# A change to a kernel

A Trainium2 kernel in Tile. Each change is traced through the code before it is run; then its result is given, and at the end why.

## The inputs

From the reference program:

~~~python
kernel_name = 'mk_gnn_preln_d1_gnn_r8_49c34e'
_drawn_inputs = setup_inputs
def setup_inputs(seed: int=0):
    np.random.seed(seed)
    _w = jnp.asarray
    def _rec_inputs():
        import jax
        import jax.numpy as jnp
        _gk = jax.random.key(seed)
        x = -0.000202 + 1 * jax.random.normal(jax.random.fold_in(_gk, 1), (12500, 128), jnp.float32)
        _s = jax.random.randint(jax.random.fold_in(_gk, 2), (200000,), 0, 12500, jnp.int32)
        _d = jax.random.randint(jax.random.fold_in(_gk, 3), (200000,), 0, 12500, jnp.int32)
        _loop = jnp.arange(12500, dtype=jnp.int32)
        src = jnp.concatenate([_s, _d, _loop])
        dst = jnp.concatenate([_d, _s, _loop])
        _o = jnp.argsort(dst, stable=True)
        src = src[_o]
        dst = dst[_o]
        edge_attr_64 = 0.000155561 + 1.00019 * jax.random.normal(jax.random.fold_in(_gk, 11), (412500, 64), jnp.float32)
        return (x, src, dst, edge_attr_64)
    x, src, dst, edge_attr_64 = _rec_inputs()
    def _L0_gnn_setup():
        import jax, jax.numpy as jnp
        import numpy as np
        N_NODES, N_EDGES = (6250, 75000)
        NODE_DIM, EDGE_DIM = (128, 64)
        H, HD = (4, 32)
        key = jax.random.key(seed)
        k = jax.random.split(key, 6)
        node_features = jax.random.normal(k[0], (N_NODES, NODE_DIM), jnp.float32)
        edge_indices = jax.random.randint(k[1], (2, N_EDGES), 0, N_NODES, jnp.int32)
        edge_features = jax.random.normal(k[2], (N_EDGES, EDGE_DIM), jnp.float32)
        W_node = jax.random.normal(k[3], (H * HD, NODE_DIM), jnp.float32) / np.sqrt(NODE_DIM).astype(np.float32)
        W_edge = jax.random.normal(k[4], (H * HD, EDGE_DIM), jnp.float32) / np.sqrt(EDGE_DIM).astype(np.float32)
        a = jax.random.normal(k[5], (H, 3 * HD), jnp.float32)
        return {'node_features': node_features, 'edge_indices': edge_indices, 'edge_features': edge_features, 'W_node': W_node, 'W_edge': W_edge, 'a': a}
    _L0_gnn_all = _L0_gnn_setup()
    _L0_gnn_in = {k: v for k, v in _L0_gnn_all.items() if k in ('W_node', 'W_edge', 'a')}
    del _L0_gnn_all
    return {'x': x, 'src': src, 'dst': dst, 'edge_attr_64': edge_attr_64, 'L0_gnn_W_node': _L0_gnn_in['W_node'], 'L0_gnn_W_edge': _L0_gnn_in['W_edge'], 'L0_gnn_a': _L0_gnn_in['a']}
def setup_inputs(seed=0):
    import zlib
    import numpy as np
    out = dict(_drawn_inputs(seed))
    spreads = {}
    factors = {}
    for name, (base, spread) in spreads.items():
        noise = np.random.default_rng([zlib.crc32(name.encode()), seed]).standard_normal(out[name].shape)
        drawn = base * np.exp(spread * noise) if base else spread * noise
        out[name] = jnp.asarray(drawn.astype(out[name].dtype))
    for name, factor in factors.items():
        out[name] = (out[name] * factor).astype(out[name].dtype)
    return out
~~~

## The kernel

This version passes the check below. Parts that the changes do not touch are left out, as marked.

~~~python
import itertools
from contextlib import ExitStack
import concourse.bass as bass
import concourse.tile as tile
from concourse import mybir
from concourse.bass import ds
from concourse.masks import make_identity
from concourse._compat import with_exitstack
F32 = mybir.dt.float32
BF16 = mybir.dt.bfloat16
I32 = mybir.dt.int32
AF = mybir.ActivationFunctionType
OP = mybir.AluOpType
AX = mybir.AxisListType
ENG = mybir.EngineType
P = 128
N = 12500
D = 128
E = 412500
K = 64
H = 4
HD = D // H
T = 7
CE = T * P
CT = 2 * T
NCH = -(-E // CE)
LAST = -(-(E - (NCH - 1) * CE) // P)
SB = 4
CB = 2 * SB
NBT = -(-NCH // CB)
NSC = NBT * SB
NC2 = NSC * 2
COLS = NSC * CT
HALF = 4 * P
MB = 2
MC = MB * CB
W = 32
NB = -(-N // P)
NQ = NB * (P // W)
GB = 7
XB = 9
XS = 3
FH = 2 * H
HB = HD + 1
ROW = FH + H * HB
R = CB * H
NQT = P // R
STOPS = (0, 18, 37)
AW = HD + 3
BUF = max(CE, MC * 2 * AW, CB * H * AW)
BANKS = 2
BIG = 2.0**100
EPS = 1e-5
def tiles_of(sc):
    return [T if c < NCH - 1 else max(LAST, 4) for c in (2 * sc, 2 * sc + 1) if c < NCH]
def filled(sc):
    return [T if c < NCH - 1 else LAST for c in (2 * sc, 2 * sc + 1) if c < NCH]
def parts():
    got, b0 = [], 0
    for n in [GB] * 13 + [3, NB - 13 * GB - 3]:
        last = (b0 + n) * P + 2 * W
        b = next((b for b in range(MB - 1, NBT, MB) if (b + 1) * CB * CE * N >= last * E), NBT - 1)
        got.append((b0, n, b if b0 + n < NB else NBT - 1))
        b0 += n
    return got
def groups_of(n):
    if n <= 4:
        return [(0, n, 0)]
    return [(0, 4, 0), (n - 4, 4, n - 4)]
@with_exitstack
def kernel_body(
# ... lines 72 to 82 left out
):
    nc = tc.nc
    NG = -(-NC2 // P)
    const = ctx.enter_context(tc.tile_pool(name="const", bufs=1))
    dram = ctx.enter_context(tc.tile_pool(name="dram", bufs=1, space=bass.MemoryType.DRAM))
    table = dram.tile([NB * P, ROW], F32, name="table")
    pens = dram.tile([NC2, CE + 1], F32, name="pens")
    ident = const.tile([P, P], F32, name="ident")
    make_identity(nc, ident)
    rsame = const.tile([P, W], F32, name="rsame")
    tsel = const.tile([P, P // W], F32, name="tsel")
    riota = const.tile([P, W], F32, name="riota")
    nc.gpsimd.iota(riota, pattern=[[1, W]], base=0, channel_multiplier=0,
                   allow_small_or_imprecise_dtypes=True)
    eps = const.tile([P, 1], F32, name="eps")
    nc.vector.memset(eps, EPS)
    rcol = const.tile([P, 1], F32, name="rcol")
    floor = const.tile([P, NC2], F32, name="floor")
    acc = const.tile([P, NQ, AW], F32, name="acc")
    lastm = const.tile([P, NC2, 2], F32, name="lastm")
    new = const.tile([P, NC2], F32, name="new")
    nid = const.tile([P, NC2 // 4], F32, name="nid")
    q0 = const.tile([1, NC2], I32, name="q0")
    least_i = const.tile([1, NC2], I32, name="least_i")
    wa3 = const.tile([P, SB, R], F32, name="wa3")
    tn = const.tile([P, NB, H], F32, name="tn")
    ext = const.tile([P, NG, 2], F32, name="ext")
    base = const.tile([1, NC2], F32, name="base")
    bad = const.tile([1, NC2], F32, name="bad")
    left_row = const.tile([1, NSC], F32, name="left_row")
    down = const.tile([1, NSC], F32, name="down")
    nc.gpsimd.iota(down, pattern=[[-1, NSC]], base=NSC, channel_multiplier=0,
                   allow_small_or_imprecise_dtypes=True)
    total = const.tile([1, 1], I32, name="total")
    twb = const.tile([P, 2, 2, R], F32, name="twb")
    nc.gpsimd.memset(twb, 0.0)
    gate = const.tile([P, 1], F32, name="gate")
    rhs_bufs = []
    for i in range(3):
        r = const.tile([P, T, H, AW], F32, name=f"rhs{i}")
        nc.gpsimd.memset(r[:, :, :, HD + 1:], 1.0)
        rhs_bufs.append(r)
    carry_m = const.tile([P, 1], F32, name="carry_m")
    nc.gpsimd.memset(carry_m, 0.0)
    carry = const.tile([P, AW - 1], F32, name="carry")
    nc.gpsimd.memset(carry, 0.0)
    indices = ctx.enter_context(tc.tile_pool(name="indices", bufs=3))
    def index(b):
        got = []
        for what, name in ((src, "src"), (dst, "dst")):
            t = indices.tile([P, SB * CT], I32, name=name)
            nc.sync.dma_start(t, what[:, b * SB * CT:(b + 1) * SB * CT])
            got.append(t)
        return got
    with (
        tc.manual_schedule(),
        tc.tile_pool(name="prep1", bufs=1) as p1,
        tc.tile_pool(name="prep2", bufs=2) as p2,
        tc.tile_pool(name="prep_ps", bufs=2, space=bass.MemoryType.PSUM) as pps,
    ):
        wn = p1.tile([P, D], F32, name="wn")
        nc.scalar.dma_start(wn, w_node)
        we = p1.tile([P, 2, K], F32, name="we")
        for s in range(2):
            nc.scalar.dma_start(we[:, s, :], w_edge)
        ac = p1.tile([P, 3], F32, name="ac")
        nc.scalar.dma_start(ac, a_col)
        dchs = []
        for g in range(NG):
            n = min(P, NC2 - g * P)
            dch = p1.tile([P, CE], I32, name=f"dch{g}")
            nc.scalar.dma_start(dch[:n, :], dstc[g * P:g * P + n, :])
            dchs.append(dch)
        pid = p1.tile([P, 1], I32, name="pid")
        nc.gpsimd.iota(pid, pattern=[[0, 1]], base=0, channel_multiplier=1)
        pr = p1.tile([P, 2], I32, name="pr")
        nc.vector.tensor_scalar(pr[:, 0:1], pid, W - 1, None, op0=OP.bitwise_and)
        nc.vector.tensor_scalar(pr[:, 1:2], pid, 5, None, op0=OP.arith_shift_right)
        prf = p1.tile([P, 2], F32, name="prf")
# ... lines 162 to 164 left out
        nc.vector.tensor_scalar(rsame, riota, rcol, None, op0=OP.is_equal)
        a_diag = p1.tile([P, 3, H], F32, name="a_diag")
        nc.vector.tensor_tensor(a_diag, ac[:, :, None].to_broadcast([P, 3, H]),
                                tsel[:, None, :].to_broadcast([P, 3, H]), op=OP.mult)
        wall = p1.tile([P, ROW], F32, name="wall")
        pw = pps.tile([P, D], F32, name="pw", bufs=1)
# ... lines 171 to 174 left out
        pa = pps.tile([P, FH], F32, name="pw", bufs=1)
        nc.tensor.matmul(pa, wn, a_diag[:, 0:2, :].rearrange("p j h -> p (j h)"), start=True, stop=True)
        nc.vector.tensor_copy(wall[:, :FH], pa)
        pe = pps.tile([P, H], F32, name="pw", bufs=1)
# ... lines 179 to 185 left out
        def extent(g):
            n = min(P, NC2 - g * P)
            dch = dchs[g]
            rise = p2.tile([P, CE - 1], I32, name="rise", bufs=NG)
            nc.gpsimd.tensor_tensor(rise[:n, :], dch[:n, 1:], dch[:n, :CE - 1], op=OP.subtract)
            pen = p2.tile([P, CE + 1], F32, name="pen", bufs=NG)
# ... lines 192 to 203 left out
        def load_rows(b0):
            n = min(XB, NB - b0)
            full = min(n, (N - b0 * P) // P)
            xg = p2.tile([P, XB, D], F32, name="xg", bufs=4)
            nc.sync.dma_start(xg[:, :full, :],
                              x[b0 * P:(b0 + full) * P, :].rearrange("(b p) d -> p b d", p=P))
            if full < n:
                nc.vector.memset(xg[:, full, :], 0.0)
                rest = N - (b0 + full) * P
                nc.sync.dma_start(xg[:rest, full, :], x[(b0 + full) * P:N, :])
            return b0, n, xg
        def split(b0, n, xg):
            rows = p2.tile([P, XB, ROW], F32, name="rows")
            for i0 in range(0, n, XS):
                u = Rows()
                u.b0, u.m = b0 + i0, min(XS, n - i0)
                u.x, u.rows = xg[:, i0:i0 + u.m, :], rows[:, i0:i0 + u.m, :]
                u.last = (b0, n, rows) if i0 + u.m == n else None
                yield u
        def all_rows():
            starts = list(range(0, NB, XB))
            loads = [load_rows(b0) for b0 in starts[:3]]
            for i in range(len(starts)):
                yield from split(*loads[i])
                if i + 3 < len(starts):
                    loads.append(load_rows(starts[i + 3]))
        def measure(u):
            u.mv = p2.tile([P, XS, 2], F32, name="mv", bufs=4)
            for i in range(u.m):
                stats = p2.tile([P, 6], F32, name="stats")
                nc.vector.bn_stats(stats, u.x[:, i, :])
                nc.vector.bn_aggr(u.mv[:, i, :], stats)
        def deviate(u):
            u.rstd = p2.tile([P, XS], F32, name="rstd", bufs=4)
            nc.scalar.activation(u.rstd[:, :u.m], u.mv[:, :u.m, 1], AF.Sqrt, bias=eps)
            nc.vector.reciprocal(u.rstd[:, :u.m], u.rstd[:, :u.m])
            u.shift = p2.tile([P, XS], F32, name="shift", bufs=4)
            nc.vector.scalar_tensor_tensor(u.shift[:, :u.m], u.mv[:, :u.m, 0], -1.0, u.rstd[:, :u.m],
                                           op0=OP.mult, op1=OP.mult)
        def normalize(u):
            u.hn = p2.tile([P, XS, D], F32, name="hn", bufs=3)
            for i in range(u.m):
                nc.scalar.activation(u.hn[:, i, :], u.x[:, i, :], AF.Relu, scale=u.rstd[:, i:i + 1],
                                     bias=u.shift[:, i:i + 1])
        def turn(u):
            pt = pps.tile([P, XS, P], F32, name="pt")
            for i in range(u.m):
                nc.tensor.transpose(pt[:, i, :], u.hn[:, i, :], ident)
            u.hT = p2.tile([P, XS, P], F32, name="hT", bufs=3)
            nc.vector.tensor_copy(u.hT[:, :u.m, :], pt[:, :u.m, :])
        def project(u):
            u.ph = pps.tile([P, XS, ROW], F32, name="ph")
            for i in range(u.m):
                nc.tensor.matmul(u.ph[:, i, :], u.hT[:, i, :], wall, start=True, stop=True)
        def keep_rows(u):
            nc.scalar.copy(u.rows, u.ph[:, :u.m, :])
            nc.vector.memset(u.rows[:, :, FH:].rearrange("p b (h k) -> p b h k", h=H)[:, :, :, HD], 1.0)
            nc.vector.tensor_copy(tn[:, u.b0:u.b0 + u.m, :], u.ph[:, :u.m, H:FH])
            if u.last:
                b0, n, rows = u.last
                nc.scalar.dma_start(table[b0 * P:(b0 + n) * P, :].rearrange("(b p) c -> p b c", p=P),
                                    rows[:, :n, :])
# ... lines 266 to 296 left out
        pb = [pps.tile([P, NC2], F32, name=f"pb{k}", bufs=1) for k in range(2)]
# ... lines 298 to 302 left out
        low = p1.tile([P, NC2], F32, name="low")
        nc.vector.tensor_copy(low, pb[0])
        top = p1.tile([P, NC2], F32, name="top")
        nc.vector.tensor_tensor_scan(top, low, low, 0.0, op0=OP.max, op1=OP.max)
        off = p1.tile([P, NC2], F32, name="off")
# ... lines 308 to 312 left out
        bi = p1.tile([P, NC2], I32, name="bi")
        nc.vector.tensor_copy(bi, top)
        nc.vector.tensor_copy(least_i, bi[0:1, :])
        bl = p1.tile([P, NC2], I32, name="bl")
        nc.vector.tensor_scalar(bl, bi, 5, None, op0=OP.arith_shift_right)
        nc.vector.tensor_copy(q0, bl[0:1, :])
        qn = p1.tile([P, NC2], F32, name="qn")
        nc.vector.tensor_copy(qn, bl)
        bm = p1.tile([P, NC2], F32, name="bm")
        nc.vector.tensor_scalar(bl, bi, W - 1, None, op0=OP.bitwise_and)
        nc.vector.tensor_copy(bm, bl)
        later = p1.tile([P, NC2], F32, name="later")
# ... lines 325 to 328 left out
        last = p1.tile([P, NC2], F32, name="last")
        nc.vector.memset(last, 1.0)
        nc.vector.tensor_copy(last[:, :NCH - 1], new[:, 1:NCH])
        nc.vector.tensor_scalar(new[:, 1:], new[:, 1:], -BIG, None, op0=OP.mult)
        nc.vector.tensor_tensor(lastm[:, :, 1], last, later, op=OP.mult)
        nc.vector.tensor_tensor(lastm[:, :, 0], last, lastm[:, :, 1], op=OP.subtract)
        for a in range(4):
            r = slice(a * W, (a + 1) * W)
            nc.vector.tensor_scalar(nid[r, :], top[r, :].rearrange("p (b a) -> p b a", a=4)[:, :, a], rcol[r, :],
                                    None, op0=OP.add)
    stack = ctx.enter_context(ExitStack())
    work = stack.enter_context(tc.tile_pool(name="work", bufs=1))
    ps = stack.enter_context(tc.tile_pool(name="ps", bufs=1, space=bass.MemoryType.PSUM))
    bank = ps.tile([P, 2 * T * R + W + GB * 4], F32, name="exr")
    exr = [bank[:, k * T * R:(k + 1) * T * R].rearrange("p (t r) -> p t r", t=T) for k in range(2)]
    rows_ps = bank[:, 2 * T * R:2 * T * R + W]
    em_ps = bank[:, 2 * T * R + W:]
    nc.scalar.copy(rows_ps, riota)
    class Batch:
        pass
    def load(s):
        c0 = s.b * CB
        s.eft = work.tile([P, SB, CE], F32, name="eft")
        nc.sync.dma_start(s.eft, ef[s.b * SB:(s.b + 1) * SB, :, :].rearrange("j p e -> p j e"))
        s.mem = work.tile([P, 2, CE], F32, name="mem")
        for k in range(2):
            rows = dstc[c0 + 4 * k:c0 + 4 * k + 4, :]
            nc.sync.dma_start(s.mem[:, k, :].bitcast(I32), rows[:, None, :].to_broadcast([4, W, CE]))
        _, at = nc.values_load_multi_w_load_instructions(
            least_i[0:1, c0:c0 + CB], engines=[ENG.SP], min_val=0, max_val=NB * P - W,
            skip_runtime_bounds_check_because="a dst is at most N, and N + W at most NB * P")
        for i, v in enumerate(at):
            r = (i % 4) * W
            nc.sync.dma_start(twb[r:r + W, s.b % 2, i // 4, i * H:(i + 1) * H], table[ds(v, W), H:FH])
        s.hs = work.tile([P, SB * CT, ROW], F32, name="hs", bufs=2)
        s.tiles = []
        for t in range(T):
            for sc in range(s.b * SB, (s.b + 1) * SB):
                held = filled(sc) + [0, 0]
                for c in range(2):
                    i = (sc - s.b * SB) * CT + c * T + t
                    if t < held[c]:
                        s.tiles.append(i)
                    else:
                        nc.vector.memset(s.hs[:, i, :], 0.0)
    def gather(s, stop, sums=None):
        if sums is not None:
            nc.gpsimd.tensor_copy(gate, sums)
        i0 = STOPS[stop]
        i1 = STOPS[stop + 1] if stop + 1 < len(STOPS) else len(s.tiles)
        for i in s.tiles[i0:i1]:
            nc.gpsimd.indirect_dma_start(
                out=s.hs[:, i, :], out_offset=None, in_=table[:, :],
                in_offset=bass.IndirectOffsetOnAxis(ap=s.src[:, i:i + 1], axis=0))
    def load_pen(s):
        s.pen = work.tile([R, CE + 1], F32, name="pen")
        rows = pens[s.b * CB:(s.b + 1) * CB, :]
        nc.sync.dma_start(s.pen, rows[:, None, :].to_broadcast([CB, H, CE + 1]))
    def begin(s):
        for k in range(2):
            pair = 2 * s.b + k
            nc.vector.tensor_scalar(s.mem[:, k, :], s.mem[:, k, :].bitcast(I32), nid[:, pair:pair + 1], None,
                                    op0=OP.is_equal)
        s.z = ps.tile([R, CE], F32, name="z")
        for part in (slice(0, HALF), slice(HALF, CE)):
            for j in range(SB):
                nc.tensor.matmul(s.z[:, part], wa3[:, j, :], s.eft[:, j, part], start=(j == 0), stop=False)
        for part in (slice(0, HALF), slice(HALF, CE)):
            for k in range(2):
                nc.tensor.matmul(s.z[:, part], twb[:, s.b % 2, k, :], s.mem[:, k, part], start=False,
                                 stop=(k == 1))
        dk = work.tile([P, SB * CT], I32, name="dk")
        nc.vector.tensor_scalar(dk, s.dst, W - 1, None, op0=OP.bitwise_and)
        key = work.tile([P, SB * CT], F32, name="key")
        nc.vector.tensor_tensor(key.rearrange("p (c t) -> p c t", t=T), s.dst.rearrange("p (c t) -> p c t", t=T),
                                floor[:, s.b * CB:(s.b + 1) * CB, None].to_broadcast([P, CB, T]), op=OP.subtract)
        nc.vector.tensor_scalar(key, key, float(W), float(W), op0=OP.is_ge, op1=OP.mult)
        nc.vector.tensor_tensor(key, key, dk, op=OP.add)
        s.hot = []
        for j in range(SB):
            sc = s.b * SB + j
            if not tiles_of(sc):
                continue
            hot = work.tile([P, CT, W], F32, name="hot", bufs=4)
            nc.vector.tensor_tensor(hot, rows_ps[:, None, :].to_broadcast([P, CT, W]),
                                    key[:, j * CT:(j + 1) * CT, None].to_broadcast([P, CT, W]),
                                    op=OP.is_equal)
            s.hot.append(hot)
    def weigh(s):
        zst = work.tile([P, T, R], F32, name="zst")
        nc.vector.transpose(zst.rearrange("p t i -> p (t i)"),
                            s.hs.rearrange("p (q t) k -> p t q k", t=T)[:, :, :, :H])
        att = work.tile([P, BUF], F32, name="a")[:R, :CE]
        def grouped(what, g):
            return what.rearrange("r (t g i) -> r g t i", g=NQT, i=R)[:, g, :, :]
        for g in range(NQT):
            nc.vector.tensor_tensor(grouped(s.z, g), grouped(s.z, g), zst[g * R:(g + 1) * R, :, :], op=OP.add)
            nc.scalar.activation(grouped(att, g), grouped(s.z, g), AF.Identity, scale=0.2)
        nc.vector.tensor_tensor(s.z, s.z, att, op=OP.max)
        up = ps.tile([P, BANKS * 512], F32, name="up")[:R, :CE]
        nc.vector.tensor_tensor_scan(up, s.pen[:, :CE], s.z, 0.0, op0=OP.add, op1=OP.max)
        m = work.tile([P, BUF], F32, name="m")[:R, :CE]
        nc.vector.tensor_tensor_scan(m[:, ::-1], s.pen[:, CE:0:-1], up[:, ::-1], 0.0, op0=OP.add, op1=OP.max)
        nc.vector.tensor_tensor(att, s.z, m, op=OP.subtract)
        both = work.tile([P, 2, T, R], F32, name="both")
# ... lines 434 to 437 left out
                                           grouped(m, g), op0=OP.mult, op1=OP.mult)
        s.ex, s.mx = exr
        for k, what in enumerate(exr):
            nc.vector.transpose(what.rearrange("p t r -> p (t r)"),
                                both[:, k, :, :].rearrange("p t r -> p (t r)"))
    def scatter(s, follow):
        out = []
        for j in range(SB):
            sc = s.b * SB + j
            tiles = tiles_of(sc)
            if not tiles:
                continue
            pa = ps.tile([P, 2, H * AW], F32, name="pa", bufs=2)
            out.append((j, len(tiles), pa))
            for c, n in enumerate(tiles):
                q = 2 * j + c
                rhs = rhs_bufs[(2 * sc + c) % 3]
                nc.scalar.copy(rhs[:, :n, :, HD + 2], s.mx[:, :n, q * H:(q + 1) * H])
                i0 = j * CT + c * T
                nc.vector.tensor_tensor(
                    rhs[:, :n, :, :HB], s.hs[:, i0:i0 + n, FH:].rearrange("p t (h d) -> p t h d", h=H),
                    s.ex[:, :n, q * H:(q + 1) * H, None].to_broadcast([P, n, H, HB]), op=OP.mult)
                for i in range(n):
                    g = i % 4
                    nc.tensor.matmul(pa[g * W:(g + 1) * W, c, :], s.hot[j][:, c * T + i, :],
                                     rhs[:, i, :, :].rearrange("p h k -> p (h k)"),
                                     start=(i < 4), stop=(i + 4 >= n), tile_position=(0, g * W))
                if c == 0 and len(out) > 1:
                    keep(s, *out[-2])
                    follow(out[-2][0])
        keep(s, *out[-1])
    def keep(s, j, n, pa):
        nc.scalar.copy(s.pas[:, 2 * j:2 * j + n, :], pa[:, :n, :])
    merged = {}
    def collect(s):
        n = s.chunks
        t2 = ps.tile([P, CB, AW], F32, name="t2")
        for h in range(H):
            nc.tensor.matmul(t2[h * W:(h + 1) * W, :n, :], rsame, s.pas[:, :n, h * AW:(h + 1) * AW],
                             start=True, stop=True, tile_position=(0, h * W))
        k = s.b % MB
        if k == 0:
            merged["r"] = work.tile([P, AW, MC + 1], F32, name="r")
        at = 1 + k * CB
        nc.scalar.copy(merged["r"][:, :, at:at + n], t2[:, :n, :].rearrange("p c d -> p d c"))
    def merge(g, n):
        c0 = g * MC
        r = merged["r"]
        f = ps.tile([P, BANKS * 512], F32, name="up")[:, :(AW - 1) * (MC + 1)].rearrange("p (d c) -> p d c", d=AW - 1)
        nc.vector.memset(f[:, :, 0], 0.0)
        m = r[:, AW - 1, 1:n + 1]
        run = work.tile([P, MC + 1], F32, name="run")
        nc.vector.tensor_copy(run[:, 0:1], carry_m)
        mc = work.tile([P, MC], F32, name="mc")
        nc.vector.tensor_scalar(mc[:, :n], m, 0.0, None, op0=OP.max)
        nc.vector.tensor_tensor_scan(run[:, 1:n + 1], new[:, c0:c0 + n], mc[:, :n], run[:, 0:1],
                                     op0=OP.add, op1=OP.max)
        nc.vector.tensor_copy(carry_m, run[:, n:n + 1])
        dif = work.tile([P, 2, MC], F32, name="dif")
        nc.vector.tensor_tensor(dif[:, 0, :n], run[:, 0:n], run[:, 1:n + 1], op=OP.subtract)
        nc.vector.tensor_tensor(dif[:, 0, :n], dif[:, 0, :n], new[:, c0:c0 + n], op=OP.add)
        nc.vector.tensor_tensor(dif[:, 1, :n], m, run[:, 1:n + 1], op=OP.subtract)
        nc.scalar.activation(f[:, :HD + 1, 1:n + 1], dif[:, 0, None, :n].to_broadcast([P, HD + 1, n]), AF.Exp)
        scale = work.tile([P, MC], F32, name="scale")
        nc.scalar.activation(scale[:, :n], dif[:, 1, :n], AF.Exp)
        nc.vector.tensor_scalar(f[:, HD + 1, 1:n + 1], new[:, c0:c0 + n], 1.0 / BIG, 1.0, op0=OP.mult, op1=OP.add)
        nc.vector.tensor_copy(r[:, :AW - 1, 0], carry)
        part = r[:, :HD + 1, 1:n + 1]
        nc.vector.tensor_tensor(part, part, scale[:, None, :n].to_broadcast([P, HD + 1, n]), op=OP.mult)
        val = work.tile([P, CE], F32, name="up")[:, :(AW - 1) * (MC + 1)]
        val = val.rearrange("p (d c) -> p d c", d=AW - 1)
        if n < MC:
            nc.vector.memset(f[:, :, n + 1:], 0.0)
            nc.vector.memset(r[:, :, n + 1:], 0.0)
        nc.vector.tensor_tensor_scan(val.rearrange("p d c -> p (d c)"), f.rearrange("p d c -> p (d c)"),
                                     r[:, :AW - 1, :].rearrange("p d c -> p (d c)"), 0.0,
                                     op0=OP.mult, op1=OP.add)
        nc.vector.tensor_copy(carry, val[:, :, n])
        put = work.tile([P, BUF], F32, name="a")[:, :MC * 2 * AW].rearrange("p (c j d) -> p c j d", c=MC, j=2)
        here = ps.tile([P, MC, 2], F32, name="t2")[:, :n, :]
        nc.vector.tensor_copy(here, lastm[:, c0:c0 + n, :])
        nc.vector.tensor_tensor(put[:, :n, :, AW - 1], here, run[:, 1:n + 1, None].to_broadcast([P, n, 2]),
                                op=OP.mult)
        for k in range(2):
            nc.vector.tensor_tensor(put[:, :n, k, :AW - 1], val[:, :, 1:n + 1].rearrange("p d c -> p c d"),
                                    here[:, :, k:k + 1].to_broadcast([P, n, AW - 1]), op=OP.mult)
        for i0 in range(0, n, CB):
            k = min(CB, n - i0)
            _, got = nc.values_load_multi_w_load_instructions(
                q0[0:1, c0 + i0:c0 + i0 + k], engines=[ENG.DVE], min_val=0, max_val=NQ - 2,
                skip_runtime_bounds_check_because="a dst is at most N, so its column is at most N // W")
            for i, v in enumerate(got):
                cols = acc[:, ds(v, 2), :]
                nc.vector.tensor_tensor(cols, cols, put[:, i0 + i, :, :], op=OP.add)
    def count_windows():
        nc.vector.memset(ext[:, :, 1], 0.0)
        for g in range(NG):
            n = min(P, NC2 - g * P)
            dch = work.tile([P, CE], I32, name="up")
            nc.sync.dma_start(dch[:n, :], dstc[g * P:g * P + n, :])
            nc.vector.tensor_reduce(ext[:n, g, 1:2], dch[:n, :], AX.X, OP.max)
        far = work.tile([P, NG], I32, name="far")
        nc.vector.tensor_tensor(far, ext[:, :, 1], ext[:, :, 0], op=OP.subtract)
        nc.vector.tensor_scalar(far, far, 5, None, op0=OP.arith_shift_right)
        more = work.tile([P, NG], F32, name="more")
        nc.vector.tensor_copy(more, far)
        row = ps.tile([1, NC2], F32, name="t2")
        for g in range(NG):
            n = min(P, NC2 - g * P)
            nc.tensor.matmul(row[:, g * P:g * P + n], more[:n, g:g + 1], ident[:n, :n], start=True, stop=True)
        both = work.tile([1, NC2], F32, name="both")
        nc.vector.tensor_tensor(both, row, bad, op=OP.add)
        by_step = both.rearrange("p (s c) -> p s c", c=2)
        nc.vector.tensor_tensor(left_row, by_step[:, :, 0], by_step[:, :, 1], op=OP.max)
        sum_f = work.tile([1, 1], F32, name="sum_f")
        nc.vector.tensor_reduce(sum_f, left_row, AX.X, OP.add)
        need = work.tile([P, CE], F32, name="up")[0:1, :NC2]
        nc.vector.memset(need, 0.0)
        for b0, n, b in parts():
            c = (b + 1) * CB
            if c < NCH:
                nc.vector.memset(need[:, c:c + 1], float((b0 + n) * (P // W)))
        nc.vector.tensor_tensor(both, q0, need, op=OP.is_lt)
        more_f = work.tile([1, 1], F32, name="more_f")
        nc.vector.tensor_reduce(more_f, both, AX.X, OP.add)
        nc.vector.tensor_scalar(more_f, more_f, 1.0, None, op0=OP.min)
        nc.vector.tensor_tensor(total, more_f, sum_f, op=OP.max)
    def finish(pool, psum, tag, bufs, em, b0, n):
        q = slice(b0 * 4, (b0 + n) * 4)
        full = min(n, (N - b0 * P) // P)
        left = N - (b0 + full) * P
        xg = pool.tile([P, GB, D], F32, name="xg")
        nc.sync.dma_start(xg[:, :full, :], x[b0 * P:(b0 + full) * P, :].rearrange("(b p) d -> p b d", p=P))
        if full < n:
            nc.vector.memset(xg[:, full, :], 0.0)
            nc.sync.dma_start(xg[:left, full, :], x[(b0 + full) * P:N, :])
        em = em[:, :n * 4]
        nc.scalar.activation(em, acc[:, q, AW - 1], AF.Exp, scale=-1.0)
        rest = pool.tile([P, GB * 4], F32, name="rest")[:, :n * 4]
        nc.vector.tensor_scalar(rest, acc[:, q, HD + 1], -1.0, float(E), op0=OP.mult, op1=OP.add)
        nc.vector.tensor_tensor(em, em, rest, op=OP.mult)
        nc.vector.tensor_tensor(em, em, acc[:, q, HD], op=OP.add)
        nc.vector.reciprocal(em, em)
        wgt = pool.tile([P, BUF], F32, name="a")[:, :GB * 4 * HD].rearrange("p (q d) -> p q d", d=HD)
        nc.vector.tensor_tensor(wgt[:, :n * 4, :], acc[:, q, :HD], em[:, :, None].to_broadcast([P, n * 4, HD]),
                                op=OP.mult)
        w4 = wgt.rearrange("p (b s) d -> p b s d", s=4)
        for h in range(H):
            po = psum.tile([P, GB, HD], F32, name=tag, bufs=bufs)
            for s in range(4):
                nc.tensor.matmul(po[s * W:(s + 1) * W, :n, :], ident[h * W:(h + 1) * W, h * W:(h + 1) * W],
                                 w4[h * W:(h + 1) * W, :n, s, :], start=True, stop=True,
                                 tile_position=(h * W, s * W))
            cols = slice(h * HD, (h + 1) * HD)
            nc.vector.tensor_tensor(xg[:, :n, cols], po[:, :n, :], xg[:, :n, cols], op=OP.add)
        def store():
            nc.sync.dma_start(out[b0 * P:(b0 + full) * P, :].rearrange("(b p) d -> p b d", p=P), xg[:, :full, :])
            if full < n:
                nc.sync.dma_start(out[(b0 + full) * P:N, :], xg[:left, full, :])
        return store
    batches = {}
    def batch(b):
        if b not in batches:
            s = batches[b] = Batch()
            s.b = b
            s.chunks = min(CB, NCH - b * CB)
        return batches[b]
    stores = []
    with tc.manual_schedule():
        for b in range(-1, NBT):
            if b == -1:
                for k in range(2):
                    batch(k).src, batch(k).dst = early[k]
                load_pen(batch(0))
            elif b + 2 < NBT:
                batch(b + 2).src, batch(b + 2).dst = index(b + 2)
            if b + 1 < NBT:
                load(batch(b + 1))
                if b >= 1:
                    at = 1 + (b - 1) % MB * CB
                    gather(batch(b + 1), 0, merged["r"][:, 0, at:at + 1])
                else:
                    for k in range(len(STOPS) if b < 0 else 1):
                        gather(batch(b + 1), k)
            if b >= 0:
                s = batch(b)
                weigh(s)
                if b + 1 < NBT:
                    load_pen(batch(b + 1))
                for store in stores:
                    store()
                stores.clear()
                s.pas = work.tile([P, BUF], F32, name="m")[:, :CB * H * AW].rearrange("p (c k) -> p c k", c=CB)
                def follow(j):
                    if b + 1 < NBT and j in (0, 2):
                        gather(batch(b + 1), 1 + j // 2, s.pas[:, 2 * j, 0:1])
                scatter(s, follow)
            if b + 1 < NBT:
                begin(batch(b + 1))
            if b >= 0:
                collect(batch(b))
                if (b + 1) % MB == 0 or b == NBT - 1:
                    g = b // MB
                    merge(g, min(MC, NCH - g * MC))
                del batches[b]
            if b == 3:
                count_windows()
            for b0, n, last in parts():
                if last == b:
                    stores.append(finish(work, ps, "pa", 2, em_ps, b0, n))
        for store in stores:
            store()
    stack.close()
    stack = ctx.enter_context(ExitStack())
    work = stack.enter_context(tc.tile_pool(name="rest", bufs=1))
    ps = stack.enter_context(tc.tile_pool(name="rest_ps", bufs=1, space=bass.MemoryType.PSUM))
    def window():
        neg_big = work.tile([P, 1], F32, name="neg_big")
        nc.vector.memset(neg_big, -BIG)
        ones = work.tile([1, P], F32, name="ones")
        nc.vector.memset(ones, 1.0)
        rsum = work.tile([P, P // W, W], F32, name="rsum")
        nc.vector.tensor_copy(rsum, rsame[:, None, :].to_broadcast([P, P // W, W]))
        tq = work.tile([P, NQ], F32, name="tq")
        for s in range(P // W):
            ptn = ps.tile([P, NB], F32, name="pz")
            for h in range(H):
                nc.tensor.matmul(ptn[h * W:(h + 1) * W, :], ident[s * W:(s + 1) * W, s * W:(s + 1) * W],
                                 tn[s * W:(s + 1) * W, :, h], start=True, stop=True,
                                 tile_position=(s * W, h * W))
            nc.vector.tensor_copy(tq.rearrange("p (b s) -> p b s", s=P // W)[:, :, s], ptn)
        hit = work.tile([1, NSC], F32, name="hit")
        nc.vector.scalar_tensor_tensor(hit, left_row, 0.0, down, op0=OP.is_gt, op1=OP.mult)
        first = work.tile([1, 1], F32, name="first")
        nc.vector.tensor_reduce(first, hit, AX.X, OP.max)
        sel = work.tile([1, NSC], F32, name="sel")
        nc.vector.tensor_scalar(sel, down, first, None, op0=OP.is_equal)
        got = work.tile([1, 3], F32, name="got")
        rows = [base.rearrange("p (s c) -> p s c", c=2)[:, :, c] for c in range(2)]
        for i, row in enumerate([left_row] + rows):
            nc.vector.tensor_tensor(hit, sel, row, op=OP.mult)
            nc.vector.tensor_reduce(got[:, i:i + 1], hit, AX.X, OP.add)
        nc.vector.tensor_tensor(left_row, left_row, sel, op=OP.subtract)
        start = work.tile([1, 2], F32, name="start")
        nc.vector.scalar_tensor_tensor(start, got[:, 0:1].to_broadcast([1, 2]), float(W), got[:, 1:3],
                                       op0=OP.mult, op1=OP.add)
        none = work.tile([1, 1], F32, name="none")
        nc.vector.tensor_scalar(none, first, 0.0, 1e6, op0=OP.is_equal, op1=OP.mult)
        nc.vector.tensor_scalar(start, start, none, None, op0=OP.add)
        vals = work.tile([1, 3], I32, name="vals")
        nc.vector.tensor_scalar(first, first, -1.0, float(NSC), op0=OP.mult, op1=OP.add)
        nc.vector.tensor_scalar(vals[:, 0:1], first, float(NSC - 1), None, op0=OP.min)
        low = work.tile([1, 2], F32, name="low")
        nc.vector.tensor_scalar(low, start, float(W * (NQ - 2)), 0.0, op0=OP.min, op1=OP.max)
        nc.vector.tensor_copy(vals[:, 1:3], low)
        nc.vector.tensor_scalar(vals[:, 1:3], vals[:, 1:3], 5, None, op0=OP.arith_shift_right)
        sc = nc.values_load(vals[0:1, 0:1], engines=[ENG.SP], min_val=0, max_val=NSC - 1)
        q = [nc.values_load(vals[0:1, 1 + c:2 + c], engines=[ENG.DVE], min_val=0, max_val=NQ - 2)
             for c in range(2)]
        eft = work.tile([P, CE], F32, name="eft")
        nc.sync.dma_start(eft, ef[ds(sc, 1), :, :].rearrange("o p e -> p (o e)"))
        src_w = work.tile([P, CT], I32, name="src_w")
        nc.sync.dma_start(src_w, src.rearrange("p (s t) -> p s t", t=CT)[:, ds(sc, 1), :])
        dw = work.tile([P, CT], I32, name="dst_w")
        nc.sync.dma_start(dw, dst.rearrange("p (s t) -> p s t", t=CT)[:, ds(sc, 1), :])
        hs = work.tile([P, CT, ROW], F32, name="hs")
# ... lines 704 to 707 left out
        pst = ps.tile([P, 2], F32, name="pz")
        nc.tensor.matmul(pst, ones, start, start=True, stop=True)
        stc = work.tile([P, 2], F32, name="stc")
        nc.vector.tensor_copy(stc, pst)
        rel = work.tile([P, 2, T], F32, name="rel")
        nc.vector.tensor_tensor(rel, dw.rearrange("p (c t) -> p c t", c=2),
                                stc[:, :, None].to_broadcast([P, 2, T]), op=OP.subtract)
        far = work.tile([P, 2, T], F32, name="far")
        nc.vector.tensor_scalar(far, rel, float(W), float(W), op0=OP.is_ge, op1=OP.mult)
        nc.vector.tensor_scalar(rel, rel, 0.0, float(W), op0=OP.is_lt, op1=OP.mult)
        nc.vector.tensor_tensor(far, far, rel, op=OP.add)
        nc.vector.tensor_scalar(dw, dw, W - 1, None, op0=OP.bitwise_and)
        key_w = work.tile([P, CT], F32, name="key_w")
        nc.vector.tensor_tensor(key_w, far.rearrange("p c t -> p (c t)"), dw, op=OP.add)
        sti = work.tile([P, 2], I32, name="sti")
        nc.vector.tensor_copy(sti, stc)
        nc.vector.tensor_scalar(sti, sti, W - 1, None, op0=OP.bitwise_and)
        rem = work.tile([P, 2], F32, name="rem")
        nc.vector.tensor_copy(rem, sti)
        mask = work.tile([P, 2, 2], F32, name="mask")
        nc.vector.tensor_scalar(mask[:, :, 0], rem, rcol, None, op0=OP.is_le)
        nc.vector.tensor_scalar(mask[:, :, 1], rem, rcol, None, op0=OP.is_gt)
        hmask = work.tile([P, 2, H, 2], F32, name="hmask")
        nc.vector.tensor_tensor(hmask, mask[:, :, None, :].to_broadcast([P, 2, H, 2]),
                                tsel[:, None, :, None].to_broadcast([P, 2, H, 2]), op=OP.mult)
        hot = work.tile([P, CT, W], F32, name="hot")
        nc.vector.tensor_tensor(hot, riota[:, None, :].to_broadcast([P, CT, W]),
                                key_w[:, :, None].to_broadcast([P, CT, W]), op=OP.is_equal)
        pen = work.tile([P, CT, W], F32, name="pen")
        nc.scalar.activation(pen, hot, AF.Identity, scale=BIG, bias=neg_big)
        pz = ps.tile([P, CE], F32, name="pz2")
        for part in (slice(0, HALF), slice(HALF, CE)):
            nc.tensor.matmul(pz[:W, part], wa3[:, 0, :], eft[:, part], start=True, stop=True)
        ze = work.tile([W, CE], F32, name="ze")
        nc.vector.tensor_copy(ze, pz[:W, :])
        pzt = ps.tile([P, T, W], F32, name="pz")
        for t in range(T):
            nc.tensor.transpose(pzt[:, t, :], ze[:, t * P:(t + 1) * P], ident[:W, :W])
        z = work.tile([P, CT, H], F32, name="z")
# ... lines 747 to 750 left out
        pt = ps.tile([P, 4, P], F32, name="pt")
# ... lines 752 to 754 left out
        hot_t = work.tile([P, 4, P], F32, name="hot_t")
        nc.scalar.copy(hot_t, pt)
        fade = work.tile([P, 2, 2], F32, name="fade")
        d = work.tile([P, 2, 2, H, 2], F32, name="d")
        for c in range(2):
            g = work.tile([P, T, H, W], F32, name="g")
# ... lines 761 to 763 left out
            pg = ps.tile([P, T * P], F32, name="pg")
            for i in range(T):
                nc.tensor.transpose(pg[:, i * P:(i + 1) * P], g[:, i, :, :].rearrange("p h r -> p (h r)"), ident)
            zmax = work.tile([P, 1], F32, name="zmax")
# ... lines 768 to 770 left out
            u = work.tile([P, 2], F32, name="u")
            nc.vector.scalar_tensor_tensor(u, tt, zmax, mask[:, c, :], op0=OP.add, op1=OP.mult)
            tm = work.tile([P, 2, 2], F32, name="tm")
# ... lines 774 to 780 left out
        dr = work.tile([P, 2, 2 * H], F32, name="dr")
        nc.vector.tensor_reduce(dr, d.rearrange("p c k h j -> p c (k h) j"), AX.X, OP.add)
        pe = ps.tile([P, CT + 2, 2 * H], F32, name="pe")
# ... lines 784 to 786 left out
        bd = work.tile([P, 2, 4, 2 * H], F32, name="bd")
        nc.vector.tensor_tensor(bd, ptm[:, :, None, :].to_broadcast([P, 2, 4, 2 * H]),
                                tsel[:, None, :, None].to_broadcast([P, 2, 4, 2 * H]), op=OP.mult)
        for i, (c, f, w, u) in enumerate(groups):
            end = groups[i + 1][1] if i + 1 < len(groups) and groups[i + 1][0] == c else T
            nc.tensor.matmul(pe[:, c * T + f:c * T + end, :].rearrange("p t k -> p (t k)"),
                             hot_t[:w * W, i, :], bd[:w * W, c, :end - f, :].rearrange("p t k -> p (t k)"),
                             start=True, stop=True)
        att = work.tile([P, CT, H], F32, name="att")
        nc.vector.tensor_tensor(att, pe[:, :CT, :H], z, op=OP.add)
        nc.vector.scalar_tensor_tensor(att, att, 0.2, att, op0=OP.mult, op1=OP.max)
        nc.vector.tensor_tensor(att, att, pe[:, :CT, H:], op=OP.subtract)
        nc.vector.tensor_scalar(att, att, 0.0, None, op0=OP.min)
        for c in range(2):
            nc.scalar.activation(rhs_bufs[c][:, :, :, HD], att[:, c * T:(c + 1) * T, :], AF.Exp)
        pa = ps.tile([P, 2, H * AW], F32, name="pa")
        pas = work.tile([P, 2, H * AW], F32, name="pas")
        t2 = ps.tile([P, 2, AW], F32, name="pt")
        for c in range(2):
            t = slice(c * T, (c + 1) * T)
            rhs = rhs_bufs[c]
            nc.vector.tensor_tensor(rhs[:, :, :, :HD],
                                    hs[:, t, FH:].rearrange("p t (h d) -> p t h d", h=H)[:, :, :, :HD],
                                    rhs[:, :, :, HD:HD + 1].to_broadcast([P, T, H, HD]), op=OP.mult)
            for i in range(T):
                k = i % 4
                nc.tensor.matmul(pa[k * W:(k + 1) * W, c, :], hot[:, c * T + i, :],
                                 rhs[:, i, :, :].rearrange("p h k -> p (h k)"),
                                 start=(i < 4), stop=(i + 4 >= T), tile_position=(0, k * W))
        nc.scalar.copy(pas, pa)
        for h in range(H):
            nc.tensor.matmul(t2[h * W:(h + 1) * W, :, :], rsame, pas[:, :, h * AW:(h + 1) * AW],
                             start=True, stop=True, tile_position=(0, h * W))
        for c in range(2):
            cols = acc[:, ds(q[c], 2), :AW - 1]
            t3 = work.tile([P, 2, AW - 1], F32, name="t3")
            nc.vector.tensor_tensor(t3, t2[:, c, None, :AW - 1].to_broadcast([P, 2, AW - 1]),
                                    mask[:, c, :, None].to_broadcast([P, 2, AW - 1]), op=OP.mult)
            old = cols[:, :, :HD + 1]
            nc.vector.tensor_tensor(old, old, fade[:, c, :, None].to_broadcast([P, 2, HD + 1]), op=OP.mult)
            nc.vector.tensor_tensor(cols, cols, t3, op=OP.add)
        rest = work.tile([1, 1], F32, name="left")
        nc.vector.tensor_reduce(rest, left_row, AX.X, OP.max)
        done = work.tile([1, 1], I32, name="done")
        nc.vector.tensor_scalar(done, rest, 0.0, None, op0=OP.is_le)
        rounds = nc.values_load(done[0:1, 0:1], min_val=0, max_val=1)
        with tc.For_i(0, rounds, 1):
            for b0 in range(0, NB, GB):
                finish(work, ps, "pt", 1, ps.tile([P, GB * 4], F32, name="pz"), b0, min(GB, NB - b0))()
    windows = nc.values_load(total[0:1, 0:1], min_val=0, max_val=NCH * NQ)
    with tc.For_i(0, windows, 1):
        window()
def kernel(x, src, dst, edge_attr_64, L0_gnn_W_node, L0_gnn_W_edge, L0_gnn_a):
    import numpy as np
    import concourse.bacc as bacc
    from concourse.bass_utils import run_bass_kernel_spmd
    def padded(v, fill):
        full = np.full((NC2 * CE,) + v.shape[1:], fill, v.dtype)
        full[:E] = v
        return full
    s = padded(np.asarray(src), 0).reshape(COLS, P)
    d = padded(np.asarray(dst), N)
    f = padded(np.asarray(edge_attr_64), 0).reshape(NSC, 2, CE, K).transpose(0, 1, 3, 2)
    arrays = {
# ... lines 851 to 857 left out
        "a_col": np.ascontiguousarray(
            np.asarray(L0_gnn_a).reshape(H, 3, HD).transpose(0, 2, 1)).reshape(D, 3),
    }
    nc = bacc.Bacc("TRN2", target_bir_lowering=False, num_devices=1)
    args = [nc.dram_tensor(f"in_{k}", v.shape, mybir.dt.from_np(v.dtype), kind="ExternalInput").ap()
            for k, v in arrays.items()]
    args.append(nc.dram_tensor("out_0", (N, D), F32, kind="ExternalOutput").ap())
    with tile.TileContext(nc) as tc:
        kernel_body(tc, *args)
    r = run_bass_kernel_spmd(nc, [{f"in_{k}": v for k, v in arrays.items()}], core_ids=[0])
    return r.results[0]["out_0"]
~~~

## The check

Each version is built for the chip and then run in the instruction-level simulator with its race detector on. The run must end, and the outputs must be finite and agree with the reference within bounds. A version can fail by a data race, a semaphore race, a deadlock, NaN or inf, wrong values, a read of memory that it has not written, or a refusal by the build. The simulator fills memory that was never written with NaN and refuses most reads of bytes that still belong to an earlier tile. Tile gives a tile its slot at its first write; tiles of one tag take their slots in the order in which the code first writes them, while other ready work may be reordered; a deadlock over slots is found when the kernel is built.

## Change 1, to the kernel above

~~~diff
--- before.py
+++ after.py
@@ -31,6 +31,7 @@
 NSC = NBT * SB
 NC2 = NSC * 2
 COLS = NSC * CT
+G = 3
 HALF = 4 * P
 MB = 2
 MC = MB * CB
@@ -52,7 +53,7 @@
 BIG = 2.0**100
 EPS = 1e-5
 def tiles_of(sc):
-    return [T if c < NCH - 1 else max(LAST, 4) for c in (2 * sc, 2 * sc + 1) if c < NCH]
+    return [T if c < NCH - 1 else max(LAST, G) for c in (2 * sc, 2 * sc + 1) if c < NCH]
 def filled(sc):
     return [T if c < NCH - 1 else LAST for c in (2 * sc, 2 * sc + 1) if c < NCH]
 def parts():
@@ -373,7 +374,7 @@
                         nc.vector.memset(s.hs[:, i, :], 0.0)
     def gather(s, stop, sums=None):
         if sums is not None:
-            nc.gpsimd.tensor_copy(gate, sums)
+            nc.gpsimd.tensor_copy(gate[:sums.shape[0], :], sums)
         i0 = STOPS[stop]
         i1 = STOPS[stop + 1] if stop + 1 < len(STOPS) else len(s.tiles)
         for i in s.tiles[i0:i1]:
@@ -441,15 +442,10 @@
             nc.vector.transpose(what.rearrange("p t r -> p (t r)"),
                                 both[:, k, :, :].rearrange("p t r -> p (t r)"))
     def scatter(s, follow):
-        out = []
+        last = None
         for j in range(SB):
             sc = s.b * SB + j
-            tiles = tiles_of(sc)
-            if not tiles:
-                continue
-            pa = ps.tile([P, 2, H * AW], F32, name="pa", bufs=2)
-            out.append((j, len(tiles), pa))
-            for c, n in enumerate(tiles):
+            for c, n in enumerate(tiles_of(sc)):
                 q = 2 * j + c
                 rhs = rhs_bufs[(2 * sc + c) % 3]
                 nc.scalar.copy(rhs[:, :n, :, HD + 2], s.mx[:, :n, q * H:(q + 1) * H])
@@ -457,23 +453,30 @@
                 nc.vector.tensor_tensor(
                     rhs[:, :n, :, :HB], s.hs[:, i0:i0 + n, FH:].rearrange("p t (h d) -> p t h d", h=H),
                     s.ex[:, :n, q * H:(q + 1) * H, None].to_broadcast([P, n, H, HB]), op=OP.mult)
-                for i in range(n):
-                    g = i % 4
-                    nc.tensor.matmul(pa[g * W:(g + 1) * W, c, :], s.hot[j][:, c * T + i, :],
-                                     rhs[:, i, :, :].rearrange("p h k -> p (h k)"),
-                                     start=(i < 4), stop=(i + 4 >= n), tile_position=(0, g * W))
-                if c == 0 and len(out) > 1:
-                    keep(s, *out[-2])
-                    follow(out[-2][0])
-        keep(s, *out[-1])
-    def keep(s, j, n, pa):
-        nc.scalar.copy(s.pas[:, 2 * j:2 * j + n, :], pa[:, :n, :])
+                pa = ps.tile([P, G * H * AW], F32, name="pa", bufs=2)
+                order = [*range(0, n - G, G), n - G] if n % G == 0 else [0, n - n % G, *range(G, n - n % G, G)]
+                for i in order:
+                    w = min(G, n - i)
+                    nc.tensor.matmul(pa[:w * W, :w * H * AW],
+                                     s.hot[j][:, c * T + i:c * T + i + w, :].rearrange("p t r -> p (t r)"),
+                                     rhs[:, i:i + w, :, :].rearrange("p t h k -> p (t h k)"),
+                                     start=(i == order[0]), stop=(i == order[-1]))
+                if last is not None:
+                    keep(s, *last)
+                    if last[0] % 2:
+                        follow(last[0] // 2)
+                last = (q, pa)
+        keep(s, *last)
+    def keep(s, q, pa):
+        for g in range(G):
+            rows = slice(g * W, (g + 1) * W)
+            nc.scalar.copy(s.pas[rows, q, :], pa[rows, g * H * AW:(g + 1) * H * AW])
     merged = {}
     def collect(s):
         n = s.chunks
         t2 = ps.tile([P, CB, AW], F32, name="t2")
         for h in range(H):
-            nc.tensor.matmul(t2[h * W:(h + 1) * W, :n, :], rsame, s.pas[:, :n, h * AW:(h + 1) * AW],
+            nc.tensor.matmul(t2[h * W:(h + 1) * W, :n, :], rsame[:G * W, :], s.pas[:G * W, :n, h * AW:(h + 1) * AW],
                              start=True, stop=True, tile_position=(0, h * W))
         k = s.b % MB
         if k == 0:
@@ -562,7 +565,7 @@
         nc.vector.tensor_reduce(more_f, both, AX.X, OP.add)
         nc.vector.tensor_scalar(more_f, more_f, 1.0, None, op0=OP.min)
         nc.vector.tensor_tensor(total, more_f, sum_f, op=OP.max)
-    def finish(pool, psum, tag, bufs, em, b0, n):
+    def finish(pool, psum, tag, em, b0, n):
         q = slice(b0 * 4, (b0 + n) * 4)
         full = min(n, (N - b0 * P) // P)
         left = N - (b0 + full) * P
@@ -582,14 +585,15 @@
         nc.vector.tensor_tensor(wgt[:, :n * 4, :], acc[:, q, :HD], em[:, :, None].to_broadcast([P, n * 4, HD]),
                                 op=OP.mult)
         w4 = wgt.rearrange("p (b s) d -> p b s d", s=4)
+        po = psum.tile([P, 2, 512], F32, name=tag)[:, :, :2 * GB * HD].rearrange("p k (h b d) -> p k h b d", h=2, d=HD)
         for h in range(H):
-            po = psum.tile([P, GB, HD], F32, name=tag, bufs=bufs)
             for s in range(4):
-                nc.tensor.matmul(po[s * W:(s + 1) * W, :n, :], ident[h * W:(h + 1) * W, h * W:(h + 1) * W],
-                                 w4[h * W:(h + 1) * W, :n, s, :], start=True, stop=True,
-                                 tile_position=(h * W, s * W))
-            cols = slice(h * HD, (h + 1) * HD)
-            nc.vector.tensor_tensor(xg[:, :n, cols], po[:, :n, :], xg[:, :n, cols], op=OP.add)
+                nc.tensor.matmul(po[s * W:(s + 1) * W, h // 2, h % 2, :n, :],
+                                 ident[:, h * W:(h + 1) * W], w4[:, :n, s, :], start=True, stop=True,
+                                 tile_position=(0, s * W))
+        for k in range(2):
+            cols = xg[:, :n, k * 2 * HD:(k + 1) * 2 * HD].rearrange("p b (h d) -> p h b d", d=HD)
+            nc.vector.tensor_tensor(cols, po[:, k, :, :n, :], cols, op=OP.add)
         def store():
             nc.sync.dma_start(out[b0 * P:(b0 + full) * P, :].rearrange("(b p) d -> p b d", p=P), xg[:, :full, :])
             if full < n:
@@ -630,7 +634,7 @@
                 s.pas = work.tile([P, BUF], F32, name="m")[:, :CB * H * AW].rearrange("p (c k) -> p c k", c=CB)
                 def follow(j):
                     if b + 1 < NBT and j in (0, 2):
-                        gather(batch(b + 1), 1 + j // 2, s.pas[:, 2 * j, 0:1])
+                        gather(batch(b + 1), 1 + j // 2, s.pas[:G * W, 2 * j + 1, 0:1])
                 scatter(s, follow)
             if b + 1 < NBT:
                 begin(batch(b + 1))
@@ -644,7 +648,7 @@
                 count_windows()
             for b0, n, last in parts():
                 if last == b:
-                    stores.append(finish(work, ps, "pa", 2, em_ps, b0, n))
+                    stores.append(finish(work, ps, "up", em_ps, b0, n))
         for store in stores:
             store()
     stack.close()
@@ -832,7 +836,7 @@
         rounds = nc.values_load(done[0:1, 0:1], min_val=0, max_val=1)
         with tc.For_i(0, rounds, 1):
             for b0 in range(0, NB, GB):
-                finish(work, ps, "pt", 1, ps.tile([P, GB * 4], F32, name="pz"), b0, min(GB, NB - b0))()
+                finish(work, ps, "pg", ps.tile([P, GB * 4], F32, name="pz"), b0, min(GB, NB - b0))()
     windows = nc.values_load(total[0:1, 0:1], min_val=0, max_val=NCH * NQ)
     with tc.For_i(0, windows, 1):
         window()
~~~

### Trace

1. Hunks in order.
- `G = 3` added.
- `tiles_of`: the last chunk is padded to `max(LAST, G)` tiles.
- `gather`: the `gate` copy takes `sums.shape[0]` partitions.
- `scatter`: one `pa` tile per chunk, `[P, 420]`, tag "pa", bufs=2; matmuls take up to 3 tiles at once, into partitions 0..w*32; new flags; `keep` and `follow` run one chunk late.
- `keep`: three ScalarE copies of diagonal blocks into `s.pas[:96]`.
- `collect`: contraction over 96 partitions.
- `finish`: one `po` of `[P, 2, 512]` under tag "up" or "pg"; K=128 matmuls with `ident` columns; two adds.
- `follow`: gate source is `s.pas[:96, 2j+1, 0:1]`.
- Both `finish` calls get the new tags.

2. Constants. CE=896. 460*896=412160, so NCH=461 and the remainder 340 gives LAST=3. NBT=58, H*AW=140, G*H*AW=420 fp32=1680 B, inside one bank. The last batch b=57 holds chunks 456..460: sc=228, 229 give [7,7], sc=230 gives [max(3,3)]=[3], sc=231 gives [].

3. `order`. For n=7, n%G=1, so order is `[0, 6, *range(3, 6, 3)]`=[0,6,3], with widths 3, 1, 3. Tiles 0-2, 6, 3-5 are each covered once. For n=3, order is `[*range(0,0,3), 0]`=[0], one matmul with start and stop. The formerly padded tile 3 of chunk 460 is dropped; `filled` gives 3 there, so it held zeroed `hs` and padded edges only.

4. Does the accumulation hold in PSUM? The Trainium skill, PSUM — Partial Sum Buffer, states that the first matmul clears the written-bits of the bank on the quadrants it writes and sets them on its own columns, and that later matmuls add where bits are set. i=0 writes `pa[:96, :420]` with start, setting bits on quadrants 0-2, columns 0..419. i=6 writes `pa[:32, :140]` without start and adds onto diagonal block 0. i=3 writes `pa[:96, :420]` and adds everywhere, with stop. No second start touches the bank. Block (g,g) holds hot_t^T rhs_t summed over tiles t in group g: g=0 has 0, 6, 3; g=1 has 1, 4; g=2 has 2, 5. Off-diagonal blocks are cross terms that `keep` never reads.

5. Are operands legal and written? The stationary `hot[:, c*T+i : +w, :]` is a contiguous 128×96 (or 128×32) fp32 slice; all CT tiles of `hot` are written in `begin`. The moving `rhs[:, i:i+w]` is contiguous, 420 columns, at most 512. Its columns `:HB` and `HD+2` are written for tiles `:n`, and `HD+1:` by the initial memset. The outputs start at partition 0, matching column tile 0. For M=96 fp32 the zero region is three quadrants, which is all that is used.

6. Does the sum over groups survive? `keep` copies `pa[g*32:(g+1)*32, g*140:(g+1)*140]` to `s.pas` on the same partitions, chunk q. `collect` contracts `rsame[:96]`, where rsame[p, r] is 1 for r equal to `rcol`, with `s.pas[:96, :n, ...]`, summing three groups per row r. `rcol` is set in left-out lines. Every column, including the constant 1 column (counts) and the max column, is a linear sum over tiles, so regrouping from four groups to three gives the same total. Partitions 96..127 of `s.pas` are never written and now never read.

7. Is every chunk kept before `collect` reads it? For a full batch q runs 0..7; keep(q-1) follows the matmuls of q, and the last `keep(s, *last)` writes q=7. For b=57, q runs 0..4 and `s.chunks`=5, so `s.pas[:96, :5]` is fully written.

8. Slots of "pa". Trip q=0 takes slot A, q=1 slot B, then keep(0) releases A. Trip q=2 writes A after keep(0), which stands earlier in program order. The first write of tile q always follows keep(q-2). The old `finish` no longer uses the tag. TensorE writing one slot while ScalarE reads the other concerns two live tiles, hence two banks; no slot cycle forms.

9. `follow`. It is called when last q is odd and another chunk follows: q=1, 3, 5 give j=0, 1, 2. q=7 gives no call, and j=3 was never acted on. j=0 gathers stop 1, j=2 gathers stop 2, as before. The gate read `s.pas[:96, 1, 0:1]` follows keep(1); `s.pas[:96, 5, 0:1]` follows keep(5). Source and `gate[:96]` both have 96 partitions from 0, in SBUF, legal for GpSimd. For b=56 all eight chunks 448..455 exist, so batch 57 gets both gathers. For b=57 the test `b + 1 < NBT` is false.

10. PSUM space, main phase. "exr" 2*7*32+32+28=508 fp32: 1 bank. "z" 896 fp32: 2. "up" 1024 fp32: 2; the new `po` is 2×512×4=4096 B, the same size. "pa" 2×1. "t2" 1 (280, or `row` NC2=464 fp32). Total 8 banks=16384 B, unchanged. Window phase: "pz" 1, "pz2" 2, "pt" 1, "pg" was 3584 B in 2 banks and becomes 4096 B in 2, "pe" 1, "pa" 1: 8 banks.

11. `po` under "up", bufs=1. In trip b the tag order is `weigh` up, `merge` f, `finish` po, then the next `weigh`. Each tile's readers (the m scan, the `val` scan, the two adds) are issued before the next tile's first write. With several `finish` calls in a trip, the next po's matmuls wait on the prior adds, which precede them. In `window`, both `pg` tiles are read before the nested loop, partly in left-out lines, and `em` uses tag "pz", separate from "pg".

12. `po` values. Per bank k, 2*7*32=448 columns; head h goes to bank h//2, columns (h%2)*224 onward, n*32 ≤ 224 contiguous. `ident[:, h*32:(h+1)*32]` transposed times `w4[:, :n, s, :]` selects rows h*32..h*32+31, as the old diagonal block did; the other 96 rows are multiplied by zero. Could 0×NaN enter? All 128 partitions of `wgt[:, :n*4]` are written, and each partition range was consumed as output by some h in the old code, so an infinity there would have reached the output rows. Padding nodes (12500..12543) in the last block land at the same r and s for every head: a non-finite value at partition h'*32+r', however, now reaches every output row through the zero products. For padding nodes `em` = exp(-acc)*(E - count)+sum; with acc zero this is E, and the reciprocal is finite. Node 12500 collects padded edges with finite sums and a positive denominator. The spread finds nothing non-finite.

13. Does a second start in one bank × quadrant harm? h=0 and h=1 write the same bank and quadrant s, at disjoint columns, each with start and stop. The second clears bits only, the data stays, and nothing accumulates afterwards. All matmuls now use row tile 0, so the different-row-tile collision cannot arise, and column tiles s*32 match the output partitions.

14. The adds. `po[:, k, :, :n, :]` is [P,2,n,32]; `cols` is rearranged to p h b d with the same shape, head 2k+h at columns (2k+h)*32. One PSUM input, three free dims. Tile orders bank k's read against the TensorE writes of that bank.

15. Weighing. No race, unwritten read, space excess or slot cycle was found. The riskiest new access is the narrower middle matmul `pa[:32, :140]` without start, closed by `start=(i == order[0])` on a full-width first matmul; next is the `s.pas` read, closed by `[:G * W]`. A builder check on mixed tile sizes in one group remains a residual risk. The version is expected to pass.

Verdict before the run: it passes the check (chance of passing: 77 in 100).

### Result

The version passed the check. It also gave the right result on a Trainium2 chip.

## Why change 1 passed

A near version failed with a data race:

~~~text
PsumBankConflict: PSUM bank conflict (core 0): PE WRITE(up_3947) and the earlier PE WRITE(up_3947) both use PSUM bank 3, partitions 0-31, and nothing orders them: the earlier instruction is PE instruction #464 and engine PE is only synchronized with PE instructions through #463. PSUM collision: two Tensor Engine matmuls from different row tiles (stationary operands at SBUF partitions 0 and 32, tiling mode 32x32) write the same PSUM bank quadrant (partitions 0-31 and 0-31) without ordering. The PE array runs different row tiles of one tiling mode concurrently; on trn2 this is NRT error 1004 (PSUM_COLLISION) at 4 or more fp32 columns per matmul and silently wrong sums at 1-2 columns.
[cut]
~~~

From that version to this one:

~~~diff
--- before.py
+++ after.py
@@ -590,7 +590,6 @@
             for s in range(4):
                 nc.tensor.matmul(po[s * W:(s + 1) * W, h // 2, h % 2, :n, :],
-                                 ident[h * W:(h + 1) * W, h * W:(h + 1) * W],
-                                 w4[h * W:(h + 1) * W, :n, s, :], start=True, stop=True,
-                                 tile_position=(h * W, s * W))
+                                 ident[:, h * W:(h + 1) * W], w4[:, :n, s, :], start=True, stop=True,
+                                 tile_position=(0, s * W))
         for k in range(2):
             cols = xg[:, :n, k * 2 * HD:(k + 1) * 2 * HD].rearrange("p b (h d) -> p h b d", d=HD)
~~~

The riskiest place is `finish`, where four heads now share one `po` tile and bank `h // 2` takes two heads. The deciding rule is in the Trainium skill, PSUM — Partial Sum Buffer: matmuls from different row tiles of one tiling mode may not write one bank and quadrant unsynchronised, even at disjoint columns, while different column tiles may share a bank. The message agrees.

The near version kept `ident[h * W:(h + 1) * W, h * W:(h + 1) * W]` and `tile_position=(h * W, s * W)`. The message names `up_3947`, stationary operands at partitions 0 and 32, and output partitions 0-31. That fits h=0 and h=1 at s=0, both in the first bank of `po`, with no reader between them.

The same matmul stood in the passing kernel. There `po = psum.tile([P, GB, HD], ...)` was taken inside the `h` loop: two live tiles lay in different banks, and a reused slot waited for the earlier head's add.

This version uses `ident[:, h * W:(h + 1) * W]`, `w4[:, :n, s, :]` and `tile_position=(0, s * W)`. All 16 matmuls contract 128 partitions from row tile 0, the 32 identity columns still select head h, and each is `start=True, stop=True` on its own columns. In `scatter`, `order` = [0, 6, 3] puts the only start on a full 96×420 write. The chip run gave the right result.

The trace in hindsight. Step 13 decided it: "All matmuls now use row tile 0" closes the collision that the near version met, although step 15 ranked the narrow `pa[:32, :140]` matmul as the riskiest access and left `finish` out. No step that the verdict rests on proved false. Step 12 overstates one reach, "every output row": a non-finite value in `w4` spreads only to the 32 rows of its block and quadrant `s`, and what is new is that it enters the other heads' columns, since the old 32×32 identity already spread it over those rows within its own head.

The result settles the doubt of step 15: the build accepts widths 3, 1, 3 in one accumulation group. It also settles, for these inputs, the zero-times-non-finite question of step 12.

Step 6 rested on left-out lines for `rcol` and step 11 for the readers of `pg`, both declared. Step 12 assumed "acc zero" and finite sums at node 12500, and no printed line initialises `acc`. The window total in step 10 counted printed tiles alone.

To carry over. When a change merges several per-iteration PSUM tiles into one tile, list for each bank and quadrant the row position in `tile_position` of every matmul that writes it. Two different row tiles of one tiling mode there with no ordering between them collide even at disjoint columns.
